# A change to a kernel

A Trainium2 kernel in raw Bass. Each change is traced through the code before it is run; then its result is given, and at the end why.

## The inputs

From the reference program:

~~~python
kernel_name = 'mk_seq_postln_d2_jaxref_r4_9a4b2d'
~~~

The reference program's inputs, by name, type and shape:

~~~text
L0_attn_x: float32 [2, 2048, 256]
L0_attn_rms1_w: float32 [256]
L0_attn_rms2_w: float32 [256]
L0_attn_in_proj_w: float32 [1024, 256]
L0_attn_conv_w: float32 [512, 4]
L0_attn_conv_b: float32 [512]
L0_attn_x_proj_w: float32 [48, 512]
L0_attn_dt_proj_w: float32 [512, 16]
L0_attn_dt_proj_b: float32 [512]
L0_attn_A_log: float32 [512, 16]
L0_attn_D_skip: float32 [512]
L0_attn_out_proj_w: float32 [256, 512]
L0_attn_fc1_w: float32 [512, 256]
L0_attn_fc1_b: float32 [512]
L0_attn_fc2_w: float32 [512, 512]
L0_attn_fc2_b: float32 [512]
L0_attn_fc3_w: float32 [256, 512]
L0_attn_fc3_b: float32 [256]
L0_ffn_Wr: float32 [256, 8]
L0_ffn_Wg: float32 [8, 256, 128]
L0_ffn_Wu: float32 [8, 256, 128]
L0_ffn_Wd: float32 [8, 128, 256]
L0_ffn_Sg: float32 [256, 256]
L0_ffn_Su: float32 [256, 256]
L0_ffn_Sd: float32 [256, 256]
L0_ffn_expert_bias: float32 [8]
L1_attn_Wq: float32 [256, 256]
L1_attn_Wk: float32 [256, 256]
L1_attn_Wv: float32 [256, 256]
L1_attn_Wo: float32 [256, 256]
L1_ffn_ln_g: float32 [256]
L1_ffn_ln_b: float32 [256]
L1_ffn_w_qkv_l: float32 [256, 1536]
L1_ffn_w_out_l: float32 [512, 256]
L1_ffn_null_q: float32 [256]
L1_ffn_rt_q: float32 [1, 256]
L1_ffn_rt_kv: float32 [1, 256]
L1_ffn_rms_g: float32 [256]
L1_ffn_w_q_h: float32 [256, 512]
L1_ffn_w_kv_h: float32 [256, 8, 128]
L1_ffn_null_kv: float32 [2, 8, 64]
L1_ffn_w_out_h: float32 [512, 256]
~~~

## The kernel

This version passes the check below. Parts that the changes do not touch are left out, as marked.

~~~python
import math
from contextlib import ExitStack
import concourse.bass as bass
from concourse import mybir
F32 = mybir.dt.float32
BF16 = mybir.dt.bfloat16
F32R = mybir.dt.float32r
I32 = mybir.dt.int32
U32 = mybir.dt.uint32
ALU = mybir.AluOpType
ACT = mybir.ActivationFunctionType
AXX = mybir.AxisListType.X
P = 128
D = 256
DH = D // P
# ... lines 16 to 18 left out
GT = 4
GN = GT * P
GROUPS = TOK // GN
# ... lines 22 to 38 left out
class Alloc:
# ... lines 40 to 45 left out
    def sb(self, name, shape, dt=F32):
        return self.ctx.enter_context(self.nc.sbuf_tensor(f"{self.tag}_{name}", shape, dt))
    def ps(self, name, shape=(P, GN), dt=F32):
        return self.ctx.enter_context(self.nc.psum_tensor(f"{self.tag}_{name}", list(shape), dt))
    def sem(self, name):
        self.sems.append(self.nc.alloc_semaphore(name=f"{self.tag}_{name}"))
# ... lines 52 to 100 left out
MB = DI // P
NS = 16
# ... lines 103 to 106 left out
RMS_EPS = 1e-6
# ... lines 108 to 114 left out
Q = 2 * NS
ON_PE, ON_DVE = 2, (0, 1, 3)
DR, SR, RR, CR = 6, 4, 4, 3
# ... lines 118 to 151 stand in the diff
    order = [("turn1", 0, k) for k in range(DH)] + [("conv", 0, ON_PE)] + [("rows", 0, 0), ("steps", 0, 0), ("steps", 0, 1)]
# ... lines 153 to 159 stand in the diff
def emptied(kind, i, k):
    return {"turn1": ("xT1_full", DH * i + k + 1), "project": ("u_out", MB * i + k + 1), "conv": ("conv_done", MB * (i - 1) + k + 1) if i else ("first_conv", 1), "rows": ("dbc_out", i + 1),
            "steps": ("dt_abs", MB * i + k + 1), "back": ("back_out", GT * i + k + 1),
            "mix": ("x1_full", GT * i + k + 1), "gates": ("z_out", GT * i + k + 1),
            "turn2": ("xT2_full", DH * i + k + 1), "hidden1": ("h1_done", HB * i + k + 1),
            "hidden2": ("h2_done", HB * i + k + 1), "out": ("y_out", GT * i + k + 1)}[kind]
def mamba_phase(nc, X, K, I):
    with ExitStack() as ctx:
# ... lines 168 to 184 left out
        xs1, xs2 = A.sb("xs1", [P, GT, D]), A.sb("xs2", [P, GT, D])
        xT1, xT2 = A.sb("xT1", [P, DH, GN]), A.sb("xT2", [P, DH, GN])
# ... lines 187 to 195 left out
        last = A.sb("last", [P, NS, MB])
        ss1, ss2, rstd1, rstd2 = (A.sb(n, [P, GT]) for n in ("ss1", "ss2", "rstd1", "rstd2"))
# ... lines 198 to 211 left out
        S = {n: A.sem(n) for n in (
            "x_first", "x_rest", "w_first", "w_in", "a_exp", "ln_raw", "ln_one", "a_neg", "made", "diags", "stat3", "root_in1", "root_in2", "root_in3",
            "squared1", "rstd1_done", "xs1_full", "xT1_full", "halo", "u_out", "opened", "conv_in", "conv_step", "first_taps", "first_conv", "first_abs", "first_ex", "first_w", "first_rest", "first_log", "first_log_full", "first_dt",
            "taps_made", "taps_stored", "conv_done", "u_full", "b_step", "b_split",
            "dbc_out", "rows_stored",
            "ramp_out", "dt_abs", "ex_done", "w_done", "one_off", "rest_done", "log_raw", "log_done", "log_full", "dt_done", "wdt_done", "w_moved",
# ... lines 218 to 243 left out
        LAST = GROUPS - 1
# ... lines 245 to 254 left out
        def _(sp):
# ... lines 256 to 301 left out
            for k in range(CR):
                for came in (b_in, c_in):
                    sp.wait_ge(came[k], 16 * len(range(k, Q * GROUPS, CR)))
        @block.gpsimd
        def _(pool):
# ... lines 307 to 316 left out
            def weigh(i, q):
                n = Q * i + q
# ... lines 319 to 322 left out
                                op=ALU.mult).then_inc(S["seen_full"], 1)
            def root(k, ss, rstd, i):
                pool.wait_ge(S["squared" + k], i + 1)
# ... lines 326 to 331 stand in the diff
                g.tensor_tensor(out=xi, in0=xi, in1=xs2[:, :, :], op=ALU.add).then_inc(S["x1_added"], 1)
            def finishes(i):
                pool.wait_ge(S["var3"], i + 1)
                since(pool, "x_done", GT * i)
                g.tensor_scalar(mv[:, :, 1], mv[:, :, 1], 1.0, LN_EPS, ALU.mult, ALU.add).then_inc(S["root_in3"], 1)
                g.tensor_scalar(shift3[:, :], mv[:, :, 0], -1.0, 0.0, ALU.mult, ALU.add).then_inc(S["root_in3"], 1)
                pool.wait_ge(S["root_in3"], 2 * i + 2)
                g.tensor_tensor(out=rstd3[:, :], in0=mv[:, :, 1], in1=K["neghalf"][:, :], op=ALU.pow).then_inc(S["rstd3_done"], 1)
                pool.wait_ge(S["rstd3_done"], i + 1)
                g.tensor_tensor(out=shift3[:, :], in0=shift3[:, :], in1=rstd3[:, :], op=ALU.mult).then_inc(S["shift3_done"], 1)
            def dt_rest(i, h):
                pool.wait_ge(S["one_off"], 2 * i + h)
                g.tensor_tensor(out=flat(ex[:, :, :]), in0=half(dt, h), in1=flat(ex[:, :, :]), op=ALU.subtract).then_inc(S["rest_done"], 1)
            def dt_log(i, h):
                pool.wait_ge(S["log_done"], 2 * i + h)
                pool.wait_ge(S["rest_done"], 2 * i + h + 1)
                g.tensor_tensor(out=flat(ln[:, :, :]), in0=flat(ln[:, :, :]), in1=flat(ex[:, :, :]), op=ALU.subtract).then_inc(S["log_full"], 1)
            def dt_sum(i, h):
                pool.wait_ge(S["log_full"], 2 * i + h + 1)
                g.tensor_tensor(out=half(dt, h), in0=flat(ramp[:, :, :]), in1=flat(ln[:, :, :]), op=ALU.add).then_inc(S["dt_done"], 1)
            def dt_weight(i, h):
                pool.wait_ge(S["dt_done"], 2 * i + h + 1)
                since(pool, "w_moved", 2 * (2 * i + h))
                g.tensor_tensor(out=flat(wdt[:, :, :]), in0=half(dt, h), in1=u_half(i, h), op=ALU.mult).then_inc(S["wdt_done"], 1)
            def body(i):
                one, two, front = i >= 1, i >= 2, i < LAST
                for q in range(Q):
                    weigh(i, q)
                    if q == 2:
                        dt_rest(i, 1)
                    if q == 3 and front:
                        root("1", ss1, rstd1, i + 1)
                    if q == 4:
                        dt_log(i, 1)
                    if q == 5:
# ... lines 367 to 396 stand in the diff
            t = nc.tensor
            pe.wait_ge(S["w_first"], FIRST)
            pe.wait_ge(S["made"], MADE)
# ... lines 400 to 407 left out
            def turn1(f, hh):
                pe.wait_ge(S["xs1_full"], f + 1)
                out = take("turn1", f, hh)
                for j in range(GT):
# ... lines 412 to 421 stand in the diff
                for hh in range(DH):
                    ins = t.matmul(opening(m)[:, :], w_in[:, hh, m * P:(m + 1) * P], xT1[:, hh, :], start=(hh == 0), stop=(hh == DH - 1))
                ins.then_inc(S["opened"], 1)
            def project(f, m):
                pe.wait_ge(S["xT1_full"], DH * (f + 1))
                out = take("project", f, m)
                for hh in range(DH):
                    ins = t.matmul(out[:, :], w_in[:, hh, m * P:(m + 1) * P], xT1[:, hh, :], start=(hh == 0), stop=(hh == DH - 1))
                fill(ins, "project", f, m)
            def conv(f, m):
# ... lines 432 to 447 left out
            def steps(f, m):
# ... lines 449 to 452 left out
            def back(i, j):
# ... lines 454 to 458 left out
            def mix(i, j):
# ... lines 460 to 464 left out
            def gates(i, j):
# ... lines 466 to 470 left out
            def hidden1(i, m):
                pe.wait_ge(S["xT2_full"], DH * (i + 1))
                out = take("hidden1", i, m)
                for hh in range(DH):
                    ins = t.matmul(out[:, :], w_fc1[:, hh, m * P:(m + 1) * P], xT2[:, hh, :], start=(hh == 0), stop=(hh == DH - 1))
                fill(ins, "hidden1", i, m)
            def hidden2(i, m):
                pe.wait_ge(S["h1_done"], HB * (i + 1))
                out = take("hidden2", i, m)
                for k in range(HB):
                    ins = t.matmul(out[:, :], w_fc2[:, k, m * P:(m + 1) * P], h1[:, k, :], start=(k == 0), stop=(k == HB - 1))
                fill(ins, "hidden2", i, m)
            def outputs(i, j):
# ... lines 484 to 509 left out
            def body(i):
                one, two, front = i >= 1, i >= 2, i < LAST
                for q in range(Q):
# ... lines 513 to 518 left out
                    for kind, j, k in step_units(i, q):
# ... lines 520 to 541 left out
                        if kind == "hidden2":
                            hidden2(j, k)
            turn1(0, 0)
            turn1(0, 1)
            for m in range(MB):
                first_project(m)
            conv(0, ON_PE)
            pe.wait_ge(S["diags"], MB)
            rows(0)
            steps(0, 0)
            steps(0, 1)
            pe.wait_ge(S["w_in"], LOADED)
            for i in range(GROUPS):
# ... lines 555 to 568 stand in the diff
                hidden1(LAST, m)
            for m in range(HB):
                hidden2(LAST, m)
            for j in range(GT):
                outputs(LAST, j)
        @block.scalar
        def _(act):
# ... lines 576 to 594 left out
            def turned1(f, hh):
                out = filled("turn1", f, hh)
                a.activation(xT1[:, hh, :], out[:, :], ACT.Copy, scale=rms1[:, hh:hh + 1]).then_inc(S["xT1_full"], 1)
            def halos(f):
# ... lines 599 to 602 left out
                a.activation(ubuf[:, :, 0:CONV - 1], ubuf[:, :, GN:GN + CONV - 1], ACT.Copy, scale=goes_on[:, f:f + 1]).then_inc(S["halo"], 1)
                act.wait_ge(S["halo"], f + 1)
            def projected(f, m):
                out = filled("project", f, m)
                a.activation(ubuf[:, m, CONV - 1:], out[:, :], ACT.Copy).then_inc(S["u_out"], 1)
            def first_projected(m):
                act.wait_ge(S["opened"], m + 1)
                out = opening(m)
                a.activation(ubuf[:, m, CONV - 1:], out[:, :], ACT.Copy).then_inc(S["u_out"], 1)
# ... lines 612 to 635 left out
            def conv_out(f, m):
                out = filled("conv", f, m)
                since(act, "dt_done", 2 * f)
                a.activation(pre(m // 2)[:, m % 2, :], out[:, :], ACT.Identity, bias=conv_b[:, m:m + 1]).then_inc(S["conv_done"], 1)
            def convolved(f):
                act.wait_ge(S["conv_done"], MB * f)
                since(act, "skipped", 2 * f - 1)
                since(act, "wdt_done", 2 * f - 1)
                a.preload_act_table_set("silu_and_others")
                for h in range(2):
                    a.activation(u_half(f, h), flat(pre(h)[:, :, :]), ACT.Silu).then_inc(S["u_full"], 1)
                a.preload_act_table_set(LN_SET)
            def rows_out(f):
                out = filled("rows", f, 0)
                a.activation(dbc, out[0:48, :], ACT.Copy).then_inc(S["dbc_out"], 1)
# ... lines 651 to 657 left out
            def steps_exp(f, h):
                n = 2 * f + h
                act.wait_ge(S["dt_abs"], 2 * (n + 1))
                a.activation(ex[:, :, :], ex[:, :, :], ACT.Exp, scale=-1.0).then_inc(S["ex_done"], 1)
# ... lines 662 to 672 left out
            def turned_back(i, j):
                out = filled("back", i, j)
                a.activation(gated[:, j, :], out[:, :], ACT.Copy).then_inc(S["back_out"], 1)
            def mixed(i, j):
                out = filled("mix", i, j)
                since(act, "x1_added", i)
                a.activation(xs2[:, j, :], out[:, 0:D], ACT.Copy).then_inc(S["x1_full"], 1)
            def squares2(i):
                act.wait_ge(S["x1_full"], GT * (i + 1))
                since(act, "rstd2_done", i)
                for j in range(GT):
                    ins = a.activation(xT2[:, j // 2, j % 2 * D:(j % 2 + 1) * D], xs2[:, j, :], ACT.Square, accum_out=ss2[:, j:j + 1])
                ins.then_inc(S["squared2"], 1)
            def scaled2(i):
                act.wait_ge(S["rstd2_done"], i + 1)
                act.wait_ge(S["x1_added"], i + 1)
# ... lines 689 to 694 stand in the diff
            def gates_out(i, j):
                out = filled("gates", i, j)
                a.activation(gz[:, j, :], out[:, :], ACT.Copy).then_inc(S["z_out"], 1)
            def gates(i):
# ... lines 699 to 702 left out
            def hidden1(i, m):
                out = filled("hidden1", i, m)
                a.activation(h1[:, m, :], out[:, :], ACT.Relu, bias=b_fc1[:, m:m + 1]).then_inc(S["h1_done"], 1)
            def hidden2(i, m):
                out = filled("hidden2", i, m)
                a.activation(h2[:, m, :], out[:, :], ACT.Relu, bias=b_fc2[:, m:m + 1]).then_inc(S["h2_done"], 1)
            def outputs(i, j):
                out = filled("out", i, j)
                a.activation(xg(i, j), out[:, 0:D], ACT.Copy).then_inc(S["y_out"], 1)
            def normalized(i, j):
                act.wait_ge(S["shift3_done"], i + 1)
                a.activation(xg(i, j), xg(i, j), ACT.Identity, scale=rstd3[:, j:j + 1], bias=shift3[:, j:j + 1]).then_inc(S["x_done"], 1)
# ... lines 715 to 720 left out
            def moves(i, h):
                n = Q * i + NS * h
                act.wait_ge(S["wdt_done"], 2 * i + h)
                for mm in range(2):
                    since(act, "drive_done", 2 * n - 1 + mm)
                    a.activation(weight[mm][:, :], wdt[:, mm, :], ACT.Copy).then_inc(S["w_moved"], 1)
            def decays(n):
# ... lines 728 to 732 left out
                for s in (2 * n, 2 * n + 1):
# ... lines 734 to 736 left out
                    a.activation(decay[s % DR][:, :], dt[:, m, :], ACT.Exp, scale=a_neg[:, m, k:k + 1]).then_inc(S["decay_done"], 1)
            def body(i):
                one, two, front = i >= 1, i >= 2, i < LAST
                for q in range(Q):
# ... lines 741 to 752 stand in the diff
                        steps_raw(i, 2)
                    if q == 1:
                        steps_raw(i, 3)
# ... lines 756 to 814 stand in the diff
            a.activation(a_neg[:, :, :], a_neg[:, :, :], ACT.Exp).then_inc(S["a_exp"], 1)
            act.wait_ge(S["made"], MADE)
            a.activation(ln_one[:, :], goes_on[:, 1:2], ACT.Ln).then_inc(S["ln_raw"], 1)
            act.wait_ge(S["a_exp"], 1)
            a.activation(a_neg[:, :, :], a_neg[:, :, :], ACT.Copy, scale=-1.0).then_inc(S["a_neg"], 1)
            act.wait_ge(S["ln_raw"], 1)
            a.activation(ln_one[:, :], ln_one[:, :], ACT.Copy, scale=-1.0).then_inc(S["ln_one"], 1)
# ... lines 822 to 831 left out
            act.wait_ge(S["a_neg"], 1)
            decays(0)
            decays(1)
# ... lines 835 to 856 stand in the diff
                outputs(LAST, j)
            for j in range(GT):
                normalized(LAST, j)
        @block.vector
        def _(dve):
# ... lines 862 to 864 left out
            def drives(s):
                n, mm = divmod(s, 2)
                i, q = divmod(n, Q)
                h = q // NS
                if q % NS == 0:
                    dve.wait_ge(S["w_moved"], 2 * (2 * i + h) + mm + 1)
                since(dve, "scan_done", s - 1)
                v.tensor_tensor(out=drive[mm][:, :], in0=weight[mm][:, :], in1=bs[n % CR][:, :], op=ALU.mult).then_inc(S["drive_done"], 1)
            def scans(s):
                n, mm = divmod(s, 2)
# ... lines 875 to 884 left out
            def gate(i, h):
                dve.wait_ge(S["seen_used"], Q * i + NS * (h + 1))
# ... lines 887 to 901 left out
            def statistic(i, j):
                dve.wait_ge(S["y_out"], GT * i + j + 1)
                v.bn_stats(stat[:, j, :], xg(i, j)).then_inc(S["stat3"], 1)
            def variances(i):
                dve.wait_ge(S["stat3"], GT * (i + 1))
                since(dve, "shift3_done", i)
                for j in range(GT):
                    ins = v.bn_aggr(mv[:, j, :], stat[:, j, :])
                ins.then_inc(S["var3"], 1)
            def body(i):
                one, two, front = i >= 1, i >= 2, i < LAST
                for q in range(Q):
                    for mm in range(2):
                        drives(2 * (Q * i + q) + mm)
                    for mm in range(2):
# ... lines 917 to 930 stand in the diff
                 .then_inc(S["first_rest"] if m == 0 else S["rest_done"], 1)
                dve.wait_ge(S["first_log"], m + 1)
                dve.wait_ge(S["first_rest"] if m == 0 else S["rest_done"], 1)
# ... lines 934 to 942 left out
            for m in range(MB):
                for k in range(CONV):
                    v.tensor_scalar(tap_of(m, k), K["ident"][:, :], conv_w[:, m, k:k + 1], None, ALU.mult).then_inc(S["taps_made"], 1)
            for m in range(MB):
                v.tensor_scalar(diag_skip[:, m, :], K["ident"][:, :], skip[:, m:m + 1], None, ALU.mult).then_inc(S["diags"], 1)
# ... lines 948 to 952 left out
            first_dt(1)
            bs_came(0)
# ... lines 955 to 963 stand in the diff
E = 8
FE = 128
# ... lines 966 to 971 left out
def moe_extras(i, n):
    found = []
# ... lines 974 to 988 left out
def moe_units():
    order = [("xT", 0, m) for m in range(DH)] + [("logit", 0, 0)]
# ... lines 991 to 1002 left out
def experts_block(nc, X, K, I, T):
    Wr, Wg, Wu, Wd, Sg, Su, Sd, expert_bias = K["experts"]
    with ExitStack() as ctx:
# ... lines 1006 to 1032 left out
        S = {n: A.sem(n) for n in (
            "thin_in", "ready", "w_cut", "w_high", "w_low", "xT_full", "x_cut", "x_high", "x_low", "logit_out", "route", "gap", "tanh", "weights", "rwT_out",
            "split", "rwp_full", "gated", "upped", "silued", "prod_done", "weighted", "h_cut", "h_high", "h_low", "downed", "out_copied0",
            "out_copied1", "y_done", "norm", "var_done", "root_in", "rstd_done", "offset_done", "x_done",
            "sel_made", "next_in", "made", "ones", "ones_in", "sx_full", "sq_high", "sq_low", "sk_high", "sk_low", "sv_full")}
# ... lines 1038 to 1045 left out
        MADE, LAST = 5, UNITS * (GROUPS - 1)
# ... lines 1047 to 1089 left out
        def _(pool):
# ... lines 1091 to 1102 left out
            def root(i):
                pool.wait_ge(S["var_done"], i + 1)
                since(pool, "x_done", GT * i)
                g.tensor_scalar(mv[:, :, 1], mv[:, :, 1], 1.0, LN_EPS, ALU.mult, ALU.add).then_inc(S["root_in"], 1)
                g.tensor_scalar(offset[:, :], mv[:, :, 0], -1.0, 0.0, ALU.mult, ALU.add).then_inc(S["root_in"], 1)
                pool.wait_ge(S["root_in"], 2 * i + 2)
                g.tensor_tensor(out=rstd[:, :], in0=mv[:, :, 1], in1=K["neghalf"][:, 0:GT], op=ALU.pow).then_inc(S["rstd_done"], 1)
                pool.wait_ge(S["rstd_done"], i + 1)
                g.tensor_tensor(out=offset[:, :], in0=offset[:, :], in1=rstd[:, :], op=ALU.mult).then_inc(S["offset_done"], 1)
# ... lines 1112 to 1242 left out
        def _(act):
# ... lines 1244 to 1254 left out
            def gates(q):
# ... lines 1256 to 1325 left out
        def _(dve):
# ... lines 1327 to 1404 left out
            def adds(i, b):
                src = filled("y", i, b)
                since(dve, "x_done", GT * i)
                v.tensor_tensor(out=y[:, 2 * b:2 * b + 2, :], in0=src[:, :].rearrange("p (a d) -> p a d", d=D),
                                in1=X[:, i * GT + 2 * b:i * GT + 2 * b + 2, :], op=ALU.add).then_inc(S["y_done"], 1)
            def variances(i):
# ... lines 1411 to 1467 left out
def slide_units():
    order = []
# ... lines 1470 to 1524 left out
def sliding_block(nc, X, K, I, T):
    with ExitStack() as ctx:
# ... lines 1527 to 1543 left out
        S = {n: A.sem(n) for n in (
            "made", "xT_full", "q_high", "q_low", "k_high", "k_low", "v_full",
            "scored", "maxed", "nm_full", "nm_in", "shifted", "exped", "chosen", "mixed", "U_full", "inverted", "mq_full", "mT_full",
            "y_done", "stat_done", "var_done", "root_in", "rstd_done", "offset_done", "x_done", "rt_in", "rated", "wqkv_in")}
# ... lines 1548 to 1556 left out
        through = lambda R: sum(1 if begins(k // ROUNDS) else 2 for k in range(R + 1))
# ... lines 1558 to 1597 left out
        def _(pool):
# ... lines 1599 to 1611 left out
            def root(n):
# ... lines 1613 to 1617 left out
                g.tensor_tensor(out=rstd[:, :], in0=mv[:, 1:2], in1=K["neghalf"][:, 0:1], op=ALU.pow).then_inc(S["rstd_done"], 1)
# ... lines 1619 to 1628 left out
        def _(pe):
# ... lines 1630 to 1704 left out
            def front(n):
# ... lines 1706 to 1710 left out
            def back(n):
# ... lines 1712 to 1716 left out
            def project(n):
# ... lines 1718 to 1817 left out
        def _(dve):
# ... lines 1819 to 1850 left out
            def scale(n):
# ... lines 1852 to 1857 left out
            def adds(n):
# ... lines 1859 to 1902 left out
HW = LH * DHD
HT = HW // P
# ... lines 1905 to 1925 left out
FIRST_DIGIT = ITERS - 1 - OPENING
# ... lines 1927 to 1932 left out
def light_ahead(R):
    found = []
# ... lines 1935 to 1945 left out
def light_norms(R):
    found = []
# ... lines 1948 to 1952 left out
def light_units():
    order = [("xT", 0, m) for m in range(DH)] + [("k", 0, m) for m in range(HT)] + [("q", 0, m) for m in range(HT)]
# ... lines 1955 to 1967 left out
LAST = BATCH * QT_ * PAIRS
def heavy_units():
    order = [("kvT", 0, hh) for hh in range(DH)] + [("qT", 0, hh) for hh in range(DH)] + [("kvT", 1, hh) for hh in range(DH)]
# ... lines 1971 to 1987 left out
def light_phase(nc, X, K, I, R, out):
    T = BT
    with ExitStack() as ctx:
# ... lines 1991 to 2008 left out
        stat2, mv2, rstd2, offset = A.sb("stat2", [P, 6]), A.sb("mv2", [P, 2]), A.sb("rstd2", [P, 1]), A.sb("offset", [P, 1])
# ... lines 2010 to 2013 left out
        ones, before = A.sb("ones", [P, P]), A.sb("before", [P, P])
# ... lines 2015 to 2033 left out
        Q = old[:, 3072:5120].rearrange("p (m t) -> p m t", m=HT)
        hy, ho = halves(old, 5120, 5632), halves(old, 5632, 6144)
        invs, mixed = (old[:, lo:lo + HW].rearrange("p (m q) -> p m q", q=P) for lo in (6144, 6656))
# ... lines 2037 to 2055 left out
        hscore, hturned, mix, extra = banks[2:5], banks[0:2], [outT, bank[0]], bank[1]
        small, totals, tally = ro[:, 0:PROBLEMS], ro[:, 4:4 + PROBLEMS], ro[:, 16:16 + 4 * PROBLEMS]
        tops, tri, tot = ro[0:PROBLEMS, P:2 * P], ro[:, 2 * P:2 * P + PROBLEMS * T], ro[:, 3 * P:3 * P + PROBLEMS * T]
        S = {n: A.sem(n) for n in (
            "thin_in", "w_in", "heavy_in", "staged", "spilled", "zeroed", "made", "route", "chain",
            "w_cut", "w_high", "w_low", "x_cut", "x_high", "x_low",
            "stat_done", "mv_done", "eps_done", "rstd_done", "xs_full", "xT_full", "q_full", "k_full", "v_full",
            "scored", "maxed", "qexped", "logged", "sh_step", "sh_full", "shT_full", "shifted", "exped", "mixed", "mT_full",
            "y_done", "z_done", "stat2_done", "mv2_done", "root_in", "rstd2_done", "offset_done", "o_done",
# ... lines 2065 to 2160 left out
        def _(pool):
# ... lines 2162 to 2168 left out
                g.tensor_tensor(out=rstd[:, a:a + 1], in0=mv[:, a, 1:2], in1=K["neghalf"][:, 0:1], op=ALU.pow).then_inc(S["rstd_done"], 1)
# ... lines 2170 to 2177 left out
            def root(n):
# ... lines 2179 to 2183 left out
                g.tensor_tensor(out=rstd2[:, :], in0=mv2[:, 1:2], in1=K["neghalf"][:, 0:1], op=ALU.pow).then_inc(S["rstd2_done"], 1)
# ... lines 2185 to 2214 left out
                g.tensor_tensor(out=hrstd2[:, :], in0=hmv2[:, 1:2], in1=K["neghalf"][:, 0:1], op=ALU.pow).then_inc(S["hrstd2_done"], 1)
# ... lines 2216 to 2236 left out
            g.tensor_tensor(out=rstd[:, :], in0=mv[:, :, 1], in1=K["neghalf"][:, 0:GT], op=ALU.pow).then_inc(S["rstd_done"], GT)
# ... lines 2238 to 2308 left out
        def _(pe):
# ... lines 2310 to 2351 left out
            def scores(R_):
                n, r = divmod(R_, 2)
                last = n if ends(n) else n + 1
# ... lines 2355 to 2871 left out
            def adds(n):
                src = filled("out", n, 0)
                if n >= 2:
                    dve.wait_ge(y_out[n % 2], 16 * (n // 2))
                since(dve, "z_done", n - 1)
                tt(out=y[n % 2][:, :], in0=src[:, 0:D], in1=xc(n), op=ALU.add).then_inc(S["y_done"], 1)
# ... lines 2878 to 3056 left out
            v.tensor_scalar(diag[:, :], K["ident"][0:PROBLEMS, 0:PROBLEMS], top[:, 0:1], None, ALU.mult).then_inc(S["max_diag"], 1)
# ... lines 3058 to 3200 left out
def program(nc, A, out):
    with ExitStack() as ctx:
        X = ctx.enter_context(nc.sbuf_tensor("X", [P, TILES, D], F32))
        K = {"ident": ctx.enter_context(nc.sbuf_tensor("ident", [P, P], F32)),
             "neghalf": ctx.enter_context(nc.sbuf_tensor("neghalf", [P, GT], F32))}
        with nc.sbuf_tensor("sel", [96, 32], BF16) as K["sel"]:
# ... lines 3207 to 3225 left out
~~~

## The check

Each version is built for the chip and then run in the instruction-level simulator with its race detector on. The run must end, and the outputs must be finite and agree with the reference within bounds. A version can fail by a data race, a semaphore race, a deadlock, NaN or inf, wrong values, a read of memory that it has not written, or a refusal by the build. The simulator fills memory that was never written with NaN and refuses most reads of bytes that still belong to an earlier tile. The race detector takes semaphore waits and drains, with what follows from them, as order. Queue order serves between TensorE's matmuls and transposes, except in the row-tile case below; on another engine it does not order a compute instruction's write after an earlier compute instruction's read, whatever the distance. It also counts as data races, when nothing orders them, two engines on one PSUM bank and 32-partition quadrant, reads included; two matmuls from different row tiles of one tiling mode into one bank and quadrant; and two Pool instructions in which different Q7 cores both read or both write the same 16 partitions, the cores being counted from each operand's start partition. A wait on an engine's compute instruction covers its earlier compute instructions. Most reads of SBUF or PSUM bytes last written under another tensor's name are refused, padding included.

## Change 1, to the kernel above

~~~diff
--- before.py
+++ after.py
@@ -118,34 +118,140 @@
 def step_units(i, q):
     one, two, front = 1 <= i, 2 <= i, i < GROUPS - 1
     found = []
-    if q in (0, 1):
-        found.append(("steps", i, 2 + q))
-    if q in (1, 2, 18) and two:
-        found.append(("out", i - 2, (1, 2, 18).index(q)))
-    if q in (3, 4, 5) and one:
-        found += [("back", i - 1, j) for j in ((0,), (1, 2), (3,))[q - 3]]
-    if q in (5, 6, 7, 8) and one:
-        found.append(("mix", i - 1, q - 5))
-    if q in (7, 8, 9, 10):
-        found.append(("gates", i, q - 7))
+    if q == 0:
+        found.append(("steps", i, 2))
+    if q == 1:
+        found.append(("steps", i, 3))
+    if q == 1 and two and i < GROUPS - 1:
+        found.append(("out", i - 2, 0))
+    if q == 1 and i == GROUPS - 1:
+        found.append(("out", i - 2, 0))
+    if q == 2 and two and i < GROUPS - 1:
+        found.append(("out", i - 2, 1))
+    if q == 2 and i == GROUPS - 1:
+        found.append(("out", i - 2, 1))
+    if q == 3 and one and i < GROUPS - 1:
+        found.append(("back", i - 1, 0))
+    if q == 3 and i == GROUPS - 1:
+        found.append(("back", i - 1, 0))
+    if q == 4 and one and i < GROUPS - 1:
+        found.append(("back", i - 1, 1))
+    if q == 4 and i == GROUPS - 1:
+        found.append(("back", i - 1, 1))
+    if q == 4 and one and i < GROUPS - 1:
+        found.append(("back", i - 1, 2))
+    if q == 4 and i == GROUPS - 1:
+        found.append(("back", i - 1, 2))
+    if q == 5 and one and i < GROUPS - 1:
+        found.append(("back", i - 1, 3))
+    if q == 5 and i == GROUPS - 1:
+        found.append(("back", i - 1, 3))
+    if q == 5 and one and i < GROUPS - 1:
+        found.append(("mix", i - 1, 0))
+    if q == 5 and i == GROUPS - 1:
+        found.append(("mix", i - 1, 0))
+    if q == 6 and one and i < GROUPS - 1:
+        found.append(("mix", i - 1, 1))
+    if q == 6 and i == GROUPS - 1:
+        found.append(("mix", i - 1, 1))
+    if q == 7 and one and i < GROUPS - 1:
+        found.append(("mix", i - 1, 2))
+    if q == 7 and i == GROUPS - 1:
+        found.append(("mix", i - 1, 2))
+    if q == 7:
+        found.append(("gates", i, 0))
+    if q == 8 and one and i < GROUPS - 1:
+        found.append(("mix", i - 1, 3))
+    if q == 8 and i == GROUPS - 1:
+        found.append(("mix", i - 1, 3))
+    if q == 8:
+        found.append(("gates", i, 1))
+    if q == 9:
+        found.append(("gates", i, 2))
+    if q == 10:
+        found.append(("gates", i, 3))
     if q == 10 and front:
-        found += [("turn1", i + 1, k) for k in range(DH)]
-    if q in (11, 12, 13, 14) and front:
-        found.append(("project", i + 1, q - 11))
-    if q in (13, 15, 16, 17) and front:
-        found.append(("conv", i + 1, (13, 15, 16, 17).index(q)))
-    if q == 19 and one:
-        found += [("turn2", i - 1, k) for k in range(DH)]
+        found.append(("turn1", i + 1, 0))
+    if q == 10 and front:
+        found.append(("turn1", i + 1, 1))
+    if q == 11 and front:
+        found.append(("project", i + 1, 0))
+    if q == 11 and i == GROUPS - 1:
+        found.append(("turn2", i - 1, 0))
+    if q == 11 and i == GROUPS - 1:
+        found.append(("turn2", i - 1, 1))
+    if q == 12 and front:
+        found.append(("project", i + 1, 1))
+    if q == 12 and i == GROUPS - 1:
+        found.append(("hidden1", i - 1, 0))
+    if q == 13 and front:
+        found.append(("project", i + 1, 2))
+    if q == 13 and front:
+        found.append(("conv", i + 1, 0))
+    if q == 13 and i == GROUPS - 1:
+        found.append(("hidden1", i - 1, 1))
+    if q == 14 and front:
+        found.append(("project", i + 1, 3))
+    if q == 14 and i == GROUPS - 1:
+        found.append(("hidden1", i - 1, 2))
+    if q == 15 and front:
+        found.append(("conv", i + 1, 1))
+    if q == 15 and i == GROUPS - 1:
+        found.append(("hidden1", i - 1, 3))
+    if q == 16 and front:
+        found.append(("conv", i + 1, 2))
+    if q == 17 and front:
+        found.append(("conv", i + 1, 3))
+    if q == 17 and i == GROUPS - 1:
+        found.append(("hidden2", i - 1, 0))
+    if q == 18 and two and i < GROUPS - 1:
+        found.append(("out", i - 2, 2))
+    if q == 18 and i == GROUPS - 1:
+        found.append(("out", i - 2, 2))
+    if q == 18 and i == GROUPS - 1:
+        found.append(("hidden2", i - 1, 1))
+    if q == 19 and one and i < GROUPS - 1:
+        found.append(("turn2", i - 1, 0))
+    if q == 19 and one and i < GROUPS - 1:
+        found.append(("turn2", i - 1, 1))
+    if q == 19 and i == GROUPS - 1:
+        found.append(("hidden2", i - 1, 2))
     if q == 20 and front:
         found.append(("rows", i + 1, 0))
+    if q == 20 and i == GROUPS - 1:
+        found.append(("out", i - 2, 3))
+    if q == 20 and i == GROUPS - 1:
+        found.append(("hidden2", i - 1, 3))
+    if q == 21 and one and i < GROUPS - 1:
+        found.append(("hidden1", i - 1, 0))
+    if q == 21 and two and i < GROUPS - 1:
+        found.append(("out", i - 2, 3))
     if q == 22 and front:
-        found += [("steps", i + 1, m) for m in range(2)]
-    if q in (21, 22, 23, 24) and one:
-        found.append(("hidden1", i - 1, q - 21))
-    if q == 21 and two:
-        found.append(("out", i - 2, 3))
-    if q in (26, 27, 28, 30) and one:
-        found.append(("hidden2", i - 1, (26, 27, 28, 30).index(q)))
+        found.append(("steps", i + 1, 0))
+    if q == 22 and front:
+        found.append(("steps", i + 1, 1))
+    if q == 22 and one and i < GROUPS - 1:
+        found.append(("hidden1", i - 1, 1))
+    if q == 22 and i == GROUPS - 1:
+        found.append(("out", i - 1, 0))
+    if q == 23 and one and i < GROUPS - 1:
+        found.append(("hidden1", i - 1, 2))
+    if q == 23 and i == GROUPS - 1:
+        found.append(("out", i - 1, 1))
+    if q == 24 and one and i < GROUPS - 1:
+        found.append(("hidden1", i - 1, 3))
+    if q == 24 and i == GROUPS - 1:
+        found.append(("out", i - 1, 2))
+    if q == 25 and i == GROUPS - 1:
+        found.append(("out", i - 1, 3))
+    if q == 26 and one and i < GROUPS - 1:
+        found.append(("hidden2", i - 1, 0))
+    if q == 27 and one and i < GROUPS - 1:
+        found.append(("hidden2", i - 1, 1))
+    if q == 28 and one and i < GROUPS - 1:
+        found.append(("hidden2", i - 1, 2))
+    if q == 30 and one and i < GROUPS - 1:
+        found.append(("hidden2", i - 1, 3))
     return found
 def bank_turns():
     last = GROUPS - 1
@@ -153,7 +259,7 @@
     for i in range(GROUPS):
         for q in range(Q):
             order += step_units(i, q)
-    order += [("out", last - 1, 0)] + [(kind, last, j) for pair in ((0, 1), (2, 3)) for kind in ("back", "mix") for j in pair] + [("out", last - 1, j) for j in range(1, GT)]
+    order += [(kind, last, j) for pair in ((0, 1), (2, 3)) for kind in ("back", "mix") for j in pair]
     order += [("turn2", last, k) for k in range(DH)] + [("hidden1", last, m) for m in range(HB)] + [("hidden2", last, m) for m in range(HB)]
     order += [("out", last, j) for j in range(GT)]
     return {unit: (k % 2, k // 2, order[k - 2] if k >= 2 else None) for k, unit in enumerate(order)}
@@ -326,6 +432,11 @@
                 g.tensor_scalar(ss[:, :], ss[:, :], 1.0 / D, RMS_EPS, ALU.mult, ALU.add).then_inc(S["root_in" + k], 1)
                 pool.wait_ge(S["root_in" + k], i + 1)
                 g.tensor_tensor(out=rstd[:, :], in0=ss[:, :], in1=K["neghalf"][:, :], op=ALU.pow).then_inc(S[f"rstd{k}_done"], 1)
+            def last_root(j):
+                pool.wait_ge(S["squared2"], LAST + j + 1)
+                g.tensor_scalar(ss2[:, j:j + 1], ss2[:, j:j + 1], 1.0 / D, RMS_EPS, ALU.mult, ALU.add).then_inc(S["root_in2"], 1)
+                pool.wait_ge(S["root_in2"], LAST + j + 1)
+                g.tensor_tensor(out=rstd2[:, j:j + 1], in0=ss2[:, j:j + 1], in1=K["neghalf"][:, 0:1], op=ALU.pow).then_inc(S["rstd2_done"], 1)
             def adds(i):
                 pool.wait_ge(S["x1_full"], GT * (i + 1))
                 xi = X[:, i * GT:(i + 1) * GT, :]
@@ -367,30 +478,39 @@
                         dt_sum(i, 1)
                     if q == 6:
                         dt_weight(i, 1)
-                    if q == 10 and one:
+                    if q == 10 and one and i < LAST:
                         root("2", ss2, rstd2, i - 1)
+                    if q == 10 and i == LAST:
+                        root("2", ss2, rstd2, i - 1)
+                    if q == 10 and one and i < LAST:
                         adds(i - 1)
+                    if q == 10 and i == LAST:
+                        adds(i - 1)
+                    if q == 24 and front:
+                        dt_rest(i + 1, 0)
+                    if q == 24 and i == LAST:
+                        finishes(i - 2)
+                    if q == 26 and front:
+                        dt_log(i + 1, 0)
+                    if q == 27 and front:
+                        dt_sum(i + 1, 0)
+                    if q == 28 and front:
+                        dt_weight(i + 1, 0)
+                    if q == 29 and two and i < LAST:
+                        finishes(i - 2)
+                    if q == 30 and i == LAST:
+                        finishes(i - 1)
                     if q == 10 and i == 0:
                         pool.wait_ge(S["w_in"], LOADED)
                         with nc.allow_low_precision(reason="three parts hold every bit"):
                             split3(Steps(pool, S["b_step"]), g, b_fc3, b_rest, h2[0:1, 0, 0:D], b_rows, 1).then_inc(S["b_split"], 1)
                         pool.wait_ge(S["b_split"], 1)
-                    if q == 29 and two:
-                        finishes(i - 2)
-                    if front and q == 24:
-                        dt_rest(i + 1, 0)
-                    if front and q == 26:
-                        dt_log(i + 1, 0)
-                    if front and q == 27:
-                        dt_sum(i + 1, 0)
-                    if front and q == 28:
-                        dt_weight(i + 1, 0)
             root("1", ss1, rstd1, 0)
             for i in range(GROUPS):
                 body(i)
-            root("2", ss2, rstd2, LAST)
+            for j in range(GT):
+                last_root(j)
             adds(LAST)
-            finishes(LAST - 1)
             finishes(LAST)
         @block.tensor
         def _(pe):
@@ -412,10 +532,11 @@
                     ins = t.transpose(out[:, j * P:(j + 1) * P], xs1[:, j, hh * P:(hh + 1) * P], K["ident"][:, :])
                 fill(ins, "turn1", f, hh)
             def turn2(i, hh):
-                pe.wait_ge(S["xs2_full"], i + 1)
+                rows_ = xs1 if i == LAST else xs2
                 out = take("turn2", i, hh)
                 for j in range(GT):
-                    ins = t.transpose(out[:, j * P:(j + 1) * P], xs2[:, j, hh * P:(hh + 1) * P], K["ident"][:, :])
+                    pe.wait_ge(S["xs2_full"], i + 1 + (j if i == LAST else 0))
+                    ins = t.transpose(out[:, j * P:(j + 1) * P], rows_[:, j, hh * P:(hh + 1) * P], K["ident"][:, :])
                 fill(ins, "turn2", i, hh)
             def first_project(m):
                 pe.wait_ge(S["xT1_full"], DH)
@@ -555,14 +676,11 @@
                 body(i)
             sums(Q * GROUPS - 2)
             sums(Q * GROUPS - 1)
-            outputs(LAST - 1, 0)
             for pair in ((0, 1), (2, 3)):
                 for j in pair:
                     back(LAST, j)
                 for j in pair:
                     mix(LAST, j)
-            for j in range(1, GT):
-                outputs(LAST - 1, j)
             turn2(LAST, 0)
             turn2(LAST, 1)
             for m in range(HB):
@@ -689,6 +807,15 @@
                 for j in range(GT):
                     ins = a.activation(xs2[:, j, :], xs2[:, j, :], ACT.Copy, scale=rstd2[:, j:j + 1])
                 ins.then_inc(S["xs2_full"], 1)
+            def last_square(j):
+                act.wait_ge(S["x1_full"], GT * LAST + j + 1)
+                if j == 0:
+                    act.wait_ge(S["rstd2_done"], LAST)
+                a.activation(xT2[:, j // 2, j % 2 * D:(j % 2 + 1) * D], xs2[:, j, :], ACT.Square, accum_out=ss2[:, j:j + 1])\
+                 .then_inc(S["squared2"], 1)
+            def last_scaled(j):
+                act.wait_ge(S["rstd2_done"], LAST + j + 1)
+                a.activation(xs1[:, j, :], xs2[:, j, :], ACT.Copy, scale=rstd2[:, j:j + 1]).then_inc(S["xs2_full"], 1)
             def turned2(i, hh):
                 out = filled("turn2", i, hh)
                 a.activation(xT2[:, hh, :], out[:, :], ACT.Copy, scale=rms2[:, hh:hh + 1]).then_inc(S["xT2_full"], 1)
@@ -741,12 +868,12 @@
                     n = Q * i + q
                     if n:
                         keeps(n - 1)
-                    if q == NS - 1:
+                    if q == 15:
                         moves(i, 1)
-                    if q == Q - 1 and front:
-                        moves(i + 1, 0)
                     if q == 17:
                         gates(i)
+                    if q == 31 and front:
+                        moves(i + 1, 0)
                     if n + 2 < Q * GROUPS:
                         decays(n + 2)
                     if q == 0:
@@ -756,59 +883,155 @@
                         steps_exp(i, 1)
                     if q == 2 and front:
                         squares1(i + 1)
+                    if q == 2 and two and i < LAST:
+                        outputs(i - 2, 0)
+                    if q == 2 and i == LAST:
+                        outputs(i - 2, 0)
                     if q == 3:
                         steps_log(i, 1)
+                    if q == 3 and two and i < LAST:
+                        outputs(i - 2, 1)
+                    if q == 3 and i == LAST:
+                        outputs(i - 2, 1)
                     if q == 4 and front:
                         scaled1(i + 1)
-                    if q in (2, 3) and two:
-                        outputs(i - 2, q - 2)
-                    if q in (4, 5, 6) and one:
-                        for j in ((0,), (1, 2), (3,))[q - 4]:
-                            turned_back(i - 1, j)
-                    if q in (6, 7, 8, 9) and one:
-                        mixed(i - 1, q - 6)
-                    if q == 9 and one:
+                    if q == 4 and one and i < LAST:
+                        turned_back(i - 1, 0)
+                    if q == 4 and i == LAST:
+                        turned_back(i - 1, 0)
+                    if q == 5 and one and i < LAST:
+                        turned_back(i - 1, 1)
+                    if q == 5 and i == LAST:
+                        turned_back(i - 1, 1)
+                    if q == 5 and one and i < LAST:
+                        turned_back(i - 1, 2)
+                    if q == 5 and i == LAST:
+                        turned_back(i - 1, 2)
+                    if q == 6 and one and i < LAST:
+                        turned_back(i - 1, 3)
+                    if q == 6 and i == LAST:
+                        turned_back(i - 1, 3)
+                    if q == 6 and one and i < LAST:
+                        mixed(i - 1, 0)
+                    if q == 6 and i == LAST:
+                        mixed(i - 1, 0)
+                    if q == 7 and one and i < LAST:
+                        mixed(i - 1, 1)
+                    if q == 7 and i == LAST:
+                        mixed(i - 1, 1)
+                    if q == 8 and one and i < LAST:
+                        mixed(i - 1, 2)
+                    if q == 8 and i == LAST:
+                        mixed(i - 1, 2)
+                    if q == 8:
+                        gates_out(i, 0)
+                    if q == 9 and one and i < LAST:
+                        mixed(i - 1, 3)
+                    if q == 9 and i == LAST:
+                        mixed(i - 1, 3)
+                    if q == 9 and one and i < LAST:
                         squares2(i - 1)
-                    if q in (8, 9, 10, 11):
-                        gates_out(i, q - 8)
-                    if q == 12 and one:
-                        scaled2(i - 1)
+                    if q == 9 and i == LAST:
+                        squares2(i - 1)
+                    if q == 9:
+                        gates_out(i, 1)
+                    if q == 10:
+                        gates_out(i, 2)
+                    if q == 11:
+                        gates_out(i, 3)
                     if q == 11 and front:
                         turned1(i + 1, 0)
                         turned1(i + 1, 1)
+                    if q == 12 and one and i < LAST:
+                        scaled2(i - 1)
+                    if q == 12 and i == LAST:
+                        scaled2(i - 1)
                     if q == 12 and front:
                         halos(i + 1)
-                    if q in (12, 13, 14, 15) and front:
-                        projected(i + 1, q - 12)
-                    if q in (14, 16, 17, 18) and front:
-                        conv_out(i + 1, (14, 16, 17, 18).index(q))
-                    if q == 18 and front:
-                        convolved(i + 1)
-                    if q == 19 and two:
-                        outputs(i - 2, 2)
-                    if q == 20 and one:
+                        projected(i + 1, 0)
+                    if q == 12 and i == LAST:
                         turned2(i - 1, 0)
                         turned2(i - 1, 1)
+                    if q == 13 and front:
+                        projected(i + 1, 1)
+                    if q == 13 and i == LAST:
+                        hidden1(i - 1, 0)
+                    if q == 14 and front:
+                        projected(i + 1, 2)
+                        conv_out(i + 1, 0)
+                    if q == 14 and i == LAST:
+                        hidden1(i - 1, 1)
+                    if q == 15 and front:
+                        projected(i + 1, 3)
+                    if q == 15 and i == LAST:
+                        hidden1(i - 1, 2)
+                    if q == 16 and front:
+                        conv_out(i + 1, 1)
+                    if q == 16 and i == LAST:
+                        hidden1(i - 1, 3)
+                    if q == 17 and front:
+                        conv_out(i + 1, 2)
+                    if q == 18 and front:
+                        conv_out(i + 1, 3)
+                        convolved(i + 1)
+                    if q == 18 and i == LAST:
+                        hidden2(i - 1, 0)
+                    if q == 19 and two and i < LAST:
+                        outputs(i - 2, 2)
+                    if q == 19 and i == LAST:
+                        outputs(i - 2, 2)
+                        hidden2(i - 1, 1)
+                    if q == 20 and one and i < LAST:
+                        turned2(i - 1, 0)
+                        turned2(i - 1, 1)
+                    if q == 20 and i == LAST:
+                        hidden2(i - 1, 2)
                     if q == 21 and front:
                         rows_out(i + 1)
-                    if q == 22 and one:
+                    if q == 21 and i == LAST:
+                        outputs(i - 2, 3)
+                        hidden2(i - 1, 3)
+                    if q == 22 and one and i < LAST:
                         hidden1(i - 1, 0)
-                    if q == 22 and two:
+                    if q == 22 and two and i < LAST:
                         outputs(i - 2, 3)
                     if q == 22 and front:
                         steps_raw(i + 1, 0)
                     if q == 23 and front:
                         steps_raw(i + 1, 1)
                         steps_exp(i + 1, 0)
+                    if q == 23 and one and i < LAST:
+                        hidden1(i - 1, 1)
+                    if q == 23 and i == LAST:
+                        outputs(i - 1, 0)
+                    if q == 24 and one and i < LAST:
+                        hidden1(i - 1, 2)
+                    if q == 24 and i == LAST:
+                        outputs(i - 1, 1)
                     if q == 25 and front:
                         steps_log(i + 1, 0)
-                    if q in (23, 24, 25) and one:
-                        hidden1(i - 1, q - 22)
-                    if q in (27, 28, 29, 31) and one:
-                        hidden2(i - 1, (27, 28, 29, 31).index(q))
-                    if q == Q - 1 and two:
+                    if q == 25 and one and i < LAST:
+                        hidden1(i - 1, 3)
+                    if q == 25 and i == LAST:
+                        outputs(i - 1, 2)
+                    if q == 26 and i == LAST:
                         for j in range(GT):
                             normalized(i - 2, j)
+                        outputs(i - 1, 3)
+                    if q == 27 and one and i < LAST:
+                        hidden2(i - 1, 0)
+                    if q == 28 and one and i < LAST:
+                        hidden2(i - 1, 1)
+                    if q == 29 and one and i < LAST:
+                        hidden2(i - 1, 2)
+                    if q == 31 and one and i < LAST:
+                        hidden2(i - 1, 3)
+                    if q == 31 and two and i < LAST:
+                        for j in range(GT):
+                            normalized(i - 2, j)
+                    if q == 31 and i == LAST:
+                        for j in range(GT):
+                            normalized(i - 1, j)
             squares1(0)
             scaled1(0)
             act.wait_ge(S["w_first"], FIRST)
@@ -835,22 +1058,21 @@
             act.wait_ge(S["w_in"], LOADED)
             for i in range(GROUPS):
                 body(i)
-            outputs(LAST - 1, 0)
             for pair in ((0, 1), (2, 3)):
                 for j in pair:
                     turned_back(LAST, j)
+                if pair[0]:
+                    last_scaled(0)
+                    last_scaled(1)
                 for j in pair:
                     mixed(LAST, j)
-            squares2(LAST)
-            for j in range(1, GT):
-                outputs(LAST - 1, j)
-            scaled2(LAST)
+                    last_square(j)
+            last_scaled(2)
+            last_scaled(3)
             turned2(LAST, 0)
             turned2(LAST, 1)
             for m in range(HB):
                 hidden1(LAST, m)
-            for j in range(GT):
-                normalized(LAST - 1, j)
             for m in range(HB):
                 hidden2(LAST, m)
             for j in range(GT):
@@ -917,14 +1139,40 @@
                         if mm == 1 and Q * i + q + 1 < Q * GROUPS:
                             bs_came(Q * i + q + 1)
                         scans(2 * (Q * i + q) + mm)
-                        if one and (q, mm) == (2, 0):
+                        if (q, mm) == (2, 0) and one:
                             gate(i - 1, 1)
+                        if (q, mm) == (5, 0) and two and i < LAST:
+                            statistic(i - 2, 0)
+                        if (q, mm) == (5, 0) and i == LAST:
+                            statistic(i - 2, 0)
+                        if (q, mm) == (6, 0) and two and i < LAST:
+                            statistic(i - 2, 1)
+                        if (q, mm) == (6, 0) and i == LAST:
+                            statistic(i - 2, 1)
                         if (q, mm) == (18, 0):
                             gate(i, 0)
-                        if two and (q, mm) in ((5, 0), (6, 0), (21, 0), (24, 0)):
-                            statistic(i - 2, (5, 6, 21, 24).index(q))
-                        if two and (q, mm) == (24, 1):
+                        if (q, mm) == (20, 0) and i == LAST:
+                            statistic(i - 2, 2)
+                        if (q, mm) == (21, 0) and two and i < LAST:
+                            statistic(i - 2, 2)
+                        if (q, mm) == (22, 0) and i == LAST:
+                            statistic(i - 2, 3)
+                        if (q, mm) == (22, 1) and i == LAST:
                             variances(i - 2)
+                        if (q, mm) == (24, 0) and two and i < LAST:
+                            statistic(i - 2, 3)
+                        if (q, mm) == (24, 1) and two and i < LAST:
+                            variances(i - 2)
+                        if (q, mm) == (26, 0) and i == LAST:
+                            statistic(i - 1, 0)
+                        if (q, mm) == (27, 0) and i == LAST:
+                            statistic(i - 1, 1)
+                        if (q, mm) == (28, 0) and i == LAST:
+                            statistic(i - 1, 2)
+                        if (q, mm) == (29, 0) and i == LAST:
+                            statistic(i - 1, 3)
+                        if (q, mm) == (30, 0) and i == LAST:
+                            variances(i - 1)
             def first_dt(m):
                 dve.wait_ge(S["first_w"], m + 1)
                 v.scalar_tensor_tensor(out=ex[:, m, :], in0=ln[:, m, :], scalar=neg_one[:, :], in1=ex[:, m, :], op0=ALU.add, op1=ALU.subtract)\
@@ -955,9 +1203,6 @@
             for i in range(GROUPS):
                 body(i)
             gate(LAST, 1)
-            for j in range(GT):
-                statistic(LAST - 1, j)
-            variances(LAST - 1)
             for j in range(GT):
                 statistic(LAST, j)
             variances(LAST)
~~~

### Trace

1. Inventory of the diff, in order.
 - `step_units`: unrolled. For `i < GROUPS-1` the same units sit at the same q. For `i == GROUPS-1`, `turn2(i-1)` moves to q 11, `hidden1(i-1)` to 12..15, `hidden2(i-1)` to 17..20, `out(i-2,3)` to 20, and `out(i-1,0..3)` are new at 22..25. These set the two-bank turn order.
 - `bank_turns`: the tail loses the four `out(last-1)`.
 - Pool: `last_root(j)` on columns of ss2/rstd2, with root_in2 and rstd2_done counted per column; `finishes(LAST-2)` at q 24 and `finishes(LAST-1)` at q 30.
 - PE: `turn2(LAST)` reads xs1 and waits per j; tail `outputs(LAST-1)` removed.
 - ACT: `last_square`, `last_scaled` (xs2 to xs1); its body is rescheduled to match; the tail is reordered.
 - DVE: `statistic` and `variances` of LAST-1 move into the last body.

2. Groups before the last. "out" at q 1, 2, 18, 21; "back" at 3, 4, 4, 5; "mix" at 5..8; "hidden1" at 21..24; "hidden2" at 26, 27, 28, 30. These match the removed tuples. At q 21 hidden1 still precedes out, as before. At q 22 steps now precede hidden1(i-1,1), as they did in the old list. Nothing changes for these groups.

3. xs2_full counts. `scaled2(0..LAST-1)` gives LAST. `last_scaled(j)` brings LAST+j+1. `turn2(LAST)` waits `i + 1 + j` = LAST+1 for j=0 and LAST+4 for j=3. The increments are by one and in order, so each wait names one row.

4. Does `last_scaled` overwrite xs1 while PE still reads it? The last earlier PE reader under the name xs1 is `turn1(LAST, hh)` in body LAST-1. ACT passed `filled("turn1", ...)` in `turned1` before it drained that bank, so the read completed before the ACT write. That read is closed by `out = filled("turn1", f, hh)`.

5. squared2, root_in2 and rstd2_done. After `squares2(LAST-1)` each holds LAST. `last_square(j)` makes squared2 LAST+j+1, which is the Pool wait; root_in2 and rstd2_done follow the same sums. `last_square(0)` waits rstd2_done ≥ LAST, so Pool has finished with the old ss2. The scratch xT2 was last read by PE in `hidden1(LAST-1)`, whose filled waits ACT passed at q 13..16. `neghalf[:, 0:1]` is [P,1] against [P,1]. These counts are exact.

6. Tail cycle? PE issues back 0,1, mix 0,1, back 2,3, mix 2,3. ACT drains back 2,3 before `last_scaled(0)`, which needs only squared2 = LAST+1 and Pool's `last_root(0)`. Pool then handles later columns as ACT supplies mix 2,3. No cycle.

7. Statistics for LAST-1. The stat tile is read by `variances(LAST-2)` at (22,1) and rewritten by `statistic(LAST-1,0)` at (26,0) on DVE. Queue order does not cover write after read. In between, ACT at q 24 calls `keeps(n - 1)` and then `decays(n + 2)`, and DVE's scans use those decays. The lines inside keeps and scans are left out, so the exact wait is unseen; nothing printed shows a failure. For mv, `since(dve, "shift3_done", i)` with i=LAST-1 waits for `finishes(LAST-2)`, issued by Pool at q 24. `finishes(LAST-1)` needs x_done = GT*(LAST-1), reached by ACT at q 26, before Pool's q 30. The counts fit.

8. Now `turn2(LAST-1)` at PE q 11 waits for xs2_full, raised by ACT's `scaled2` at q 12, which needs Pool's q 10 root and adds. PE therefore stalls about one iteration. The ring waits of sums and weigh are left out, so a hang cannot be shown. The old `project` at q 11 had a similar reach, to ACT q 11.

9. h1 and h2 on the earlier schedule of the last group. h1: `hidden1(LAST-1,0)` is drained at ACT q 13. The last earlier reader under the name h1 is `hidden2(LAST-2, 3)`, in body LAST-1 at q 30, whose fill ACT waited for at q 31. That read is ordered.

10. h2: ACT writes `a.activation(h2[:, m, :], out[:, :], ACT.Relu, ...)`. There is one h2, with no parity by group. Its readers are the "out" units of the same group; the PE body of outputs is left out, but h2 is the only product of hidden2 and no other unit consumes it. Old order: out(i-2,3) at q 21, hidden2(i-1,0) at q 26, so every reader came first. New order in the last group on PE:
 - q 17: hidden2(LAST-1,0)
 - q 18: out(LAST-2,2), hidden2(LAST-1,1)
 - q 19: hidden2(LAST-1,2)
 - q 20: out(LAST-2,3), hidden2(LAST-1,3)

 ACT: `hidden2(i - 1, 0)` at q 18, `outputs(i - 2, 2)` at q 19.

11. Does any wait hold ACT's write of h2[:,0,:] until out(LAST-2,2) has read it? ACT's hidden2 waits only `filled("hidden2", i, m)`, the fill of PE's q 17 unit, which precedes out(LAST-2,2) in PE order. It says nothing about that later matmul group. Does PE hold out(LAST-2,2) for ACT? Its bank predecessor two turns back is hidden1(LAST-1,3), emptied by h1_done, drained at ACT q 16, before the h2 write. A wait for h2_done of group LAST-2 would be long met. So the PE read and the ACT write of h2[:,0,:] are unordered both ways.

12. out(LAST-2,3) is worse. Its predecessor two turns back is hidden2(LAST-1,1), emptied by `("h2_done", HB * i + k + 1)`. PE starts after ACT has stored blocks 0 and 1 of group LAST-1, so this tile certainly mixes two groups' h2. Against block 2 (ACT q 20) the access is again unordered.

13. The remaining moves: out(LAST-1,0..3) at PE q 22..25 follow all four hidden2 drains and read the right group. ACT drains them at 23..26, in bank order. `xg(LAST-1)` is written after x1_added. Nothing more here.

14. Weighing: two faults share one cause. The ACT write of h2[:,0,:] against the PE read by out(LAST-2,2) comes first and is unordered on every schedule. The wrong values from out(LAST-2,3) would appear only at the final comparison. With the race detector on, the forecast is a data race on h2 in the last group.

Verdict before the run: it fails with a data race (chance of passing: 4 in 100).

### Result

The version failed with a data race.

~~~text
RaceCondition: Single-core race (core 0)
WRITE(ma_h2) without proper synchronization with prior op READ(ma_h2) which is PE instruction #3009, but this WRITE is only synchronized with PE instructions through #3008.
Prior Instruction I-6557 :  PE Matmult wait:S[ma_h1_done]>=28 out=[dt.float32@ma_bank0_set:[[512, 128], [1, 256]]] in=[dt.float32@ma_w_fc3_set:[[1024, 128], [1, 256]], dt.float32@ma_h2_set+256:[[2048, 128], [1, 128]]] start_tensor_calc=True stop_tensor_calc=False tile_size=(128, 128) tile_position=(0, 0) 
Current Instruction I-9714 : ACT Activation wait:S[ma_bank1_full]>=145 out=[dt.float32@ma_h2_set:[[2048, 128], [1, 512]]] in=[dt.float32@ma_bank1_set:[[512, 128], [1, 512]], dt.float32@ma_b_fc2_set:[[4, 128], [1, 1]], 1, 0] func=ActivationFunctionType.Relu  update:S[ma_h2_done]++1
~~~

## Trying a fix

Step 11 found it. The read is the first matmul of out(LAST-2,2), waiting `ma_h1_done` >= 28; `ma_h2_set+256` is its j=2 block. The write is ACT's hidden2(LAST-1,0), whose `ma_bank1_full` >= 145 covers PE only through #3008, not #3009. Step 12's out(LAST-2,3) needs the same cure.

~~~diff
--- before.py
+++ after.py
@@ -203,9 +203,11 @@
     if q == 17 and front:
         found.append(("conv", i + 1, 3))
+    if q == 16 and i == GROUPS - 1:
+        found.append(("out", i - 2, 2))
+    if q == 17 and i == GROUPS - 1:
+        found.append(("out", i - 2, 3))
     if q == 17 and i == GROUPS - 1:
         found.append(("hidden2", i - 1, 0))
     if q == 18 and two and i < GROUPS - 1:
-        found.append(("out", i - 2, 2))
-    if q == 18 and i == GROUPS - 1:
         found.append(("out", i - 2, 2))
     if q == 18 and i == GROUPS - 1:
@@ -219,6 +221,4 @@
     if q == 20 and front:
         found.append(("rows", i + 1, 0))
-    if q == 20 and i == GROUPS - 1:
-        found.append(("out", i - 2, 3))
     if q == 20 and i == GROUPS - 1:
         found.append(("hidden2", i - 1, 3))
@@ -972,13 +972,15 @@
                     if q == 17 and front:
                         conv_out(i + 1, 2)
+                    if q == 17 and i == LAST:
+                        outputs(i - 2, 2)
                     if q == 18 and front:
                         conv_out(i + 1, 3)
                         convolved(i + 1)
                     if q == 18 and i == LAST:
+                        outputs(i - 2, 3)
                         hidden2(i - 1, 0)
                     if q == 19 and two and i < LAST:
                         outputs(i - 2, 2)
                     if q == 19 and i == LAST:
-                        outputs(i - 2, 2)
                         hidden2(i - 1, 1)
                     if q == 20 and one and i < LAST:
@@ -990,5 +992,4 @@
                         rows_out(i + 1)
                     if q == 21 and i == LAST:
-                        outputs(i - 2, 3)
                         hidden2(i - 1, 3)
                     if q == 22 and one and i < LAST:
~~~

Both late outputs of LAST-2 now precede every hidden2 of LAST-1 on PE, so the bank fill that ACT awaits before writing h2 also covers their reads. ACT drains in the new bank order, and `y_out` still rises in index order. The new risk is hidden2(LAST-1,0) at PE q 17 waiting for ACT's q 17 output, a reach already used by other units. Left-out ring waits and the reused stat tile remain smaller risks. Chance of passing: 85 in 100.

The patched version passed the check.

The run confirms that the h2 race is gone and that no hidden one showed; the patched version was not run on a chip. The patch cures the fault: the readers are issued before the matmuls whose fills ACT awaits, and hidden2 keeps its early places. In exchange, hidden2(LAST-1,0) on PE now takes its bank only after ACT has drained out(LAST-2,2). The passing run shows no other place to mend.

## Why change 1 failed

The deciding rule is the check's: one engine's write needs a path of semaphore waits or drains from another engine's earlier read, and a wait on an engine's compute instruction covers, of that engine's own work, only that instruction and its earlier ones. Before the change, both late outputs of a group preceded the next group's hidden2 on PE, so the fill wait covered them.

A chip would be harmed too. The Trainium skill's architecture overview has engines running in parallel and synchronizing only through semaphores. In the code, moreover, out(5,3) waits for h2_done ≥ 26, so it reads blocks 0 and 1 after group 6 has replaced them.

The trace in hindsight. The forecast before the run was right. Steps 10 and 11 decided it. Step 10 inferred the reader because the outputs body is left out, and the message confirms it. Step 12's second fault, group 5 rows computed from group 6's h2, was not run to a comparison; the patched version lacks it, since out(LAST-2,3) precedes every hidden2 of LAST-1. Steps 7 and 8 rested on left-out lines. The patch leaves turn2 at q 11, `statistic(i - 1, 0)` at (26, 0) and the per-column tail as they were, and the run passed, so those hang and stat doubts did not come true in the simulator.

To carry over. When a software-pipelined schedule moves a producer stage earlier for one group, list every reader of its single-copy output buffer from the previous group. Check that some wait of the overwriting engine, direct or through other semaphores, covers each of those reads. Of the reads of the engine that issues it, the wait for a matmul's fill covers only those issued before that matmul; a reader issued later needs another wait.
